# A change to a kernel

A Trainium2 kernel in raw Bass. Each change is traced through the code before it is run; then its result is given, and at the end why.

## The inputs

From the reference program:

~~~python
kernel_name = 'mk_decoder_preln_d1_seqx_r4_104d21'
~~~

The reference program's inputs, by name, type and shape:

~~~text
x: float32 [8, 512, 256]
ctx_1024: float32 [8, 512, 256]
mask_BxSxS2_ik1: int32 [8, 512, 512]
L0_attn_ln_g: float32 [256]
L0_attn_ln_b: float32 [256]
L0_attn_w_qkvb: float32 [256, 1024]
L0_attn_b_qkvb: float32 [1024]
L0_attn_w_out: float32 [256, 256]
L0_attn_b_out: float32 [256]
L0_xattn_gamma: float32 [256]
L0_xattn_beta: float32 [256]
L0_ffn_ln_g: float32 [256]
L0_ffn_ln_b: float32 [256]
L0_ffn_w1: float32 [1024, 256]
L0_ffn_w2: float32 [256, 1024]
~~~

## The kernel

This version passes the check below. Parts that the changes do not touch are left out, as marked.

~~~python
import math
from contextlib import ExitStack
import numpy as np
import concourse.bass as bass
from concourse import mybir
F32 = mybir.dt.float32
BF16 = mybir.dt.bfloat16
I32 = mybir.dt.int32
ALU = mybir.AluOpType
ACT = mybir.ActivationFunctionType
AX = mybir.AxisListType
P = 128
B, S, D = 8, 512, 256
NH, HD = 16, 16
NW = S // P
NT = B * NW
DC = D // P
FF = 1024
FC = FF // P
# ... lines 20 to 26 stand in the diff
LN_EPS = 1e-5
NORM_EPS = 1e-6
NEG = -9000000000000000.0
ROUND = 12582912.0
BITS = 31
BLOCK = (18, 17)
SAMPLES, SAMPLE, SAMPLE_EVERY = (5, 8), (48, 96), (48, 256)
EDGES = 4
KEPT = 64
ROUNDS = (5, 4)
# ... lines 37 to 41 left out
X_GROUPS = [(0, 2), (2, 8), (8, 14), (14, NCK)]
# ... lines 43 to 45 left out
ORDER = [(0, 0), (0, 1), (0, 2), (1, 0), (1, 1), (1, 2), (0, 3), (1, 3)] + [(b, w) for b in range(2, B) for w in range(NW)]
# ... lines 47 to 84 left out
class Chain:
    def __init__(self, engine, sem):
        self.engine, self.sem, self.k = engine, sem, 0
    def issue(self, instruction):
        self.k += 1
        instruction.then_inc(self.sem, 1)
        return self.k
    def need(self, place):
        self.engine.wait_ge(self.sem, place)
    def __call__(self, instruction):
        self.need(self.issue(instruction))
    def restart(self):
        self.engine.sem_clear(self.sem)
        self.k = 0
def decoder(nc, x, ctx, mask, ln_g, ln_b, w_qkvb, b_qkvb, w_out, b_out, x_gamma, x_beta,
# ... lines 100 to 105 left out
    with ExitStack() as stack:
        def sb(name, shape, dt=F32):
            return stack.enter_context(nc.sbuf_tensor(name, shape, dt))
        def sem(name):
            return stack.enter_context(nc.semaphore(name))
# ... lines 111 to 124 left out
        half = sb("half", [P, NH])[:, :]
# ... lines 126 to 138 left out
        nparity = sb("nparity", [P, 2])
# ... lines 140 to 151 left out
        wraw = [arena[:, k * 2 * FF:(k + 1) * 2 * FF].rearrange("p (c n) -> p c n", c=(FC, DC)[k]) for k in range(2)]
        at[0] = after_loads
        cbuf = take(NH * 48)
# ... lines 155 to 157 left out
        attn = [take(NH * P) for _ in range(2)]
        PR = take(1920)
        third = at[0]
        G2, G3, G4 = take(512), take(512), take(128)
        prod = take(1024)
        PF = [PR[:, 0:1024], take(1024)]
# ... lines 164 to 171 stand in the diff
        nT += [take(D).rearrange("p (c t) -> p c t", c=DC) for _ in range(2)]
        mixed_s = take(D)
        assert at[0] <= ARENA - NT * D, at[0]
        for c0, m0 in ((third, third + NW * D), (betas_at, betas_at + 4 * CW + NH * P)):
            ctx_s.append(arena[:, c0:c0 + NW * D].rearrange("p (k n) -> p k n", k=NW))
# ... lines 177 to 183 left out
        posm = [kexp_flat[:, k * S:(k + 1) * S] for k in range(2)]
        xg_s, xb_s, fg_s, fb_s = (sexp_flat[:, k * D:(k + 1) * D] for k in range(4))
# ... lines 186 to 195 left out
        padded = take_work(9 * 2 * CW).rearrange("p (r z) -> p r z", z=2 * CW)
        kq = [padded[:, 2 * k + 1, :] for k in range(4)]
        wo_s = take_work(DC * D).rearrange("p (c n) -> p c n", c=DC)
        utm = take_work(2 * CW)
        kt = take_work(CW)
# ... lines 201 to 205 left out
        nrm = [take_work(NH) for _ in range(3)]
        at[0] = 0
        cand = take_work(NT * FF // SEG * 8)
        cand2 = take_work(2 * FF)
        absb = [cand2[:, k * FF:(k + 1) * FF] for k in range(2)]
        habs = [cand2[:, k * D:(k + 1) * D] for k in range(8)]
        gq = [t.bitcast(BF16) for t in (cand, cand2)]
        third_block = at[0]
        hq = [take_work(FF // 2).bitcast(BF16) for _ in range(2)]
        hqT = [take_work(FF // 2).bitcast(BF16) for _ in range(2)]
        assert at[0] == third_block + 2 * FF
        gq.append(work[:, third_block:at[0]].bitcast(BF16))
# ... lines 218 to 223 stand in the diff
        def a_few(n, dt=F32):
            spare_at[0] += n
            assert spare_at[0] <= NT * FF // SEG * 2
            return spare[:, spare_at[0] - n:spare_at[0]].bitcast(dt)
        counts, steps, bounds, tops = a_few(EDGES), a_few(EDGES + 1), a_few(3), a_few(8)
        chosen = a_few(3 * EDGES).rearrange("p (a n) -> p a n", a=3)
        edge_i = a_few(EDGES + 1, I32)
        edge = edge_i.bitcast(F32)
# ... lines 232 to 264 left out
        ps = [stack.enter_context(nc.psum_tensor(f"ps{k}", [P, 512], F32)) for k in range(4)]
        psG = stack.enter_context(nc.psum_tensor("psG", [P, 1024], F32))
        psX = stack.enter_context(nc.psum_tensor("psX", [P, 512], F32))
        psY = stack.enter_context(nc.psum_tensor("psY", [P, 512], F32))
        psT = [psG[:, 0:512], psG[:, 512:1024]]
        psO = [psX[:, 0:D], psY[:, 0:D]]
        tok_ps = [ps[3], psX, psY]
        psS, psR = ps[3], [psX, psY]
        (consts, dve, pool_own, tern_ready, tern_T, tern_out, abs_ready, abs_sum,
         stat_ready, biases_ready, factors_ready, rounded, bounded, x_sums) = [sem(n) for n in (
             "consts dve pool_own tern_ready tern_T tern_out abs_ready abs_sum "
             "stat_ready biases_ready factors_ready rounded bounded x_sums").split()]
        w_in, vec_in, vec_T, vec_ready, wo_in, wraw_in, const_in = (
# ... lines 278 to 289 stand in the diff
                             "xn_T").split()]
        att_masked, xb_ready, seeded, half_masked, pool_chain = (sem(n) for n in "att_masked xb_ready seeded half_masked pool_chain".split())
        ctx_in = [sem(f"ctx_in{k}") for k in range(4)]
        (ctx_T, ctxT_ready, q_ready, q_T, qT_ready, logit_mm, logit_ready, prob_ready,
         prob_T, probT_ready, pv_ready, y_ready) = [sem(n) for n in (
             "ctx_T ctxT_ready q_ready q_T qT_ready logit_mm logit_ready prob_ready "
             "prob_T probT_ready pv_ready y_ready").split()]
        (hq_ready, hq_T, hqT_ready, up_mm, act_own, gabs,
         gr_ready, gc_ready, ga_ready, gd_ready, down_mm, out_ready, stored) = [sem(n) for n in (
             "hq_ready hq_T hqT_ready up_mm act_own gabs "
             "gr_ready gc_ready ga_ready gd_ready down_mm out_ready stored").split()]
        yn_ready, hr_ready, hs_ready, tok_mm, picked, cand_ready = [sem(n) for n in "yn_ready hr_ready hs_ready tok_mm picked cand_ready".split()]
        mixed_out, key_copied = sem("mixed_out"), sem("key_copied")
        last_known, q_early, att_moments, hid_moments, last_moments, xbeta_late = [
            sem(n) for n in "last_known q_early att_moments hid_moments last_moments xbeta_late".split()]
        (means_known, squares_known, q_known, yn_known, hn_known, hn_ready, xbeta_ready, y_scaled, x2_ready, h_scaled,
# ... lines 306 to 312 stand in the diff
        slow_whole = [sem(f"slow_whole{k}") for k in range(2)]
        slow_own = [sem(f"slow_own{k}") for k in range(2)]
        scale_ready = [sem(f"scale_ready{k}") for k in range(2)]
        C = 2
        block = stack.enter_context(nc.Block())
# ... lines 318 to 336 left out
        def load_x(engine, k, b):
            first, last = X_GROUPS[k]
            rows = x[b:b + 1, first * CT:last * CT, :].rearrange("a (n t) d -> t (a n) d", t=CT)
            engine.dma_start(xc[b * CT:(b + 1) * CT, first:last, :], rows).then_inc(x_in[k], 16)
        @block.sync
        def _(sp):
# ... lines 343 to 358 left out
            for j in range(NCK):
# ... lines 360 to 364 left out
                if j == NCK - 2:
                    sp.wait_ge(ret_mm, NCK)
                    for t, vec in ((xg_s, x_gamma), (xb_s, x_beta), (fg_s, f_g), (fb_s, f_b)):
                        sp.dma_start(t[:, :], everywhere(vec)).then_inc(const_in, 16)
                if j == NCK - 1:
                    sp.wait_ge(u_done, NCK)
                    context(2)
                sp.wait_ge(x_done, j + 1)
                for b in range(B):
                    sp.dma_start(xs[c * CT:(c + 1) * CT, w * B + b, :], xc[b * CT:(b + 1) * CT, j, :]).then_inc(xs_in[w], 16)
            sp.wait_ge(o_mm, NCK)
# ... lines 376 to 386 left out
        def _(pool):
            G = nc.gpsimd
            G.memset(ident[:, :], 0.0).then_inc(pool_own, 1)
            G.memset(block16[:, :], -1.0).then_inc(pool_own, 1)
            G.memset(ones[:, :], 1.0).then_inc(consts, 1)
            pool.wait_ge(pool_own, 2)
            blocks = block16[:, :].rearrange("p (h i) -> p h i", h=NH // DC)
            G.affine_select(out=blocks, in_=blocks, compare_op=ALU.is_ge, fill=0.0, base=0,
                            pattern=[[-HD, NH // DC], [0, HD]], channel_multiplier=1).then_inc(pool_own, 1)
            pool.wait_ge(pool_own, 3)
            G.affine_select(out=blocks, in_=blocks, compare_op=ALU.is_ge, fill=0.0, base=HD - 1,
                            pattern=[[HD, NH // DC], [0, HD]], channel_multiplier=-1).then_inc(consts, 1)
            G.affine_select(out=ident[:, :], in_=ident[:, :], compare_op=ALU.not_equal, fill=1.0,
                            base=0, pattern=[[-1, P]], channel_multiplier=1).then_inc(consts, 1)
            pool.wait_ge(consts, 3)
            G.tensor_copy(ident_b[:, :], ident[:, :]).then_inc(consts, 1)
# ... lines 403 to 413 stand in the diff
            def mask_attention(j):
                pool.wait_ge(att_out, 4 * (j + 1))
                keys = attn[j % 2].rearrange("p (h t) -> p h t", h=NH)
                G.affine_select(out=keys, in_=keys, compare_op=ALU.is_ge, fill=0.0, base=0,
                                pattern=[[0, NH], [1, P]], channel_multiplier=-1).then_inc(half_masked, 1)
                pool.wait_ge(half_masked, j + 1)
                pairs = attn[j % 2].rearrange("p (h b t) -> p h b t", h=NH, t=CT)
                G.affine_select(out=pairs, in_=pairs, compare_op=ALU.is_ge, fill=0.0, base=0,
                                pattern=[[0, NH], [-CT, B], [0, CT]], channel_multiplier=1).then_inc(att_masked, 1)
            own = Chain(pool, pool_chain)
            def key_norms(m):
# ... lines 425 to 429 left out
                G.tensor_copy(rn_wide.rearrange("p (h d) -> p h d", d=HD),
                              root.rearrange("p (h a) -> p h a", a=1).broadcast_to([P, NH, HD])).then_inc(rn_ready, 1)
            def x_added(j):
                pool.wait_ge(mixed_out, j + 1)
                pool.wait_ge(xb_ready, j + 1)
                G.tensor_tensor(xc[:, j, :], xc[:, j, :], mixed_s, ALU.add).then_inc(x_done, 1)
# ... lines 436 to 439 left out
            def row_norms(w):
                cols = slice(w * B, (w + 1) * B)
# ... lines 442 to 444 left out
                G.tensor_tensor(qs[:, cols], qs[:, cols], qr[:, cols], ALU.mult).then_inc(q_known, 1)
# ... lines 446 to 462 left out
            for j in range(NCK):
                pool.wait_ge(u_done, j + 1)
# ... lines 465 to 503 left out
            def roots(first, end, root, gain, floor, shift, ready):
# ... lines 505 to 507 left out
                G.tensor_tensor(shift[:, first:end], s1[:, first:end], root[:, first:end], ALU.mult).then_inc(ready, 1)
# ... lines 509 to 539 left out
            for i in range(2, NB):
                quantised(i)
        @block.scalar
        def _(act):
            A = nc.scalar
# ... lines 545 to 558 stand in the diff
                A.activation(upd.rearrange("p (h t) -> p h t", t=CT),
                             cbuf.rearrange("p (h s) -> p h s", s=48)[:, :, 0:CT], ACT.Copy).then_inc(upd_out, 1)
            def updates_turned(j):
                act.wait_ge(uT_mm, j + 1)
                act.wait_ge(o_mm, j)
                for e in range(2):
# ... lines 565 to 578 stand in the diff
                    act.wait_ge(o_mm, j - 1)
                A.activation(attn[j % 2][:, r * 512:(r + 1) * 512], ps[(2, 0)[r % 2]][:, :], ACT.Copy).then_inc(att_out, 1)
            def keys(m):
                act.wait_ge(k_mm, m + 1)
                act.wait_ge(n_mm, m)
# ... lines 584 to 588 left out
                last.then_inc(kraw_ready, 1)
            def key_sums_out(m):
                act.wait_ge(n_mm, m + 1)
                act.wait_ge(rn_ready, m)
                A.activation(nrm[0], ps[1][:, 0:NH], ACT.Copy, scale=-1.0).then_inc(seeded, 1)
            def key_copied_out(m):
                act.wait_ge(k_ready, m + 1)
                A.activation(ps[1][:, CW:2 * CW], kq[m % 4][:, 0:CW], ACT.Copy).then_inc(key_copied, 1)
            def mixed_copied(j):
                act.wait_ge(w_mm, j + 1)
                act.wait_ge(x_done, j)
                A.activation(mixed_s, ps[2][:, 0:D], ACT.Copy).then_inc(mixed_out, 1)
            def outputs_turned(j):
                act.wait_ge(o_mm, j + 1)
                act.wait_ge(w_mm, j)
                A.activation(oT.rearrange("p (h t) -> p h t", t=CT),
                             psR[j % 2][:, :].rearrange("p (h k t) -> p h k t", k=2, t=CT)[:, :, 1], ACT.Copy, scale=-1.0).then_inc(oT_ready, 1)
            def queries(m):
# ... lines 607 to 610 left out
                last.then_inc(dq_ready, 1)
            def betas(m):
# ... lines 613 to 616 left out
                last.then_inc(beta_ready, 1)
            def scaled_by_feature(m):
# ... lines 619 to 622 left out
                last.then_inc(nT_ready, 1)
            def queries_by_parity(j):
                act.wait_ge(att_mm, 4 * j)
                act.wait_ge(dq_ready, j + 1)
# ... lines 627 to 629 left out
                last.then_inc(qe_ready, 1)
            def normed_x(i):
# ... lines 632 to 634 left out
                A.activation(xn[i % 2][:, :], xc[:, i, :], ACT.Identity,
                             bias=mean[:, i:i + 1], scale=scale1[:, i:i + 1]).then_inc(xn_ready, 1)
            def residual(j):
                act.wait_ge(xn_ready, j + 1)
                A.activation(xc[:, j, :], xc[:, j, :], ACT.Identity,
                             bias=shift1[:, j:j + 1], scale=rstd[:, j:j + 1]).then_inc(xr_ready, 1)
            x_moments = Chain(act, x_sums)
            def input_sums(k):
                first = 8 + 3 * k
# ... lines 644 to 651 left out
            def input_squares(k):
                first = 8 + 3 * k
                for i in range(first, first + 3):
                    x_moments.need(x_moments.k - 1)
                    x_moments.issue(A.activation(scrap[i % 2], xc[:, i, :], ACT.Square, bias=mean[:, i:i + 1],
                                                 accum_out=rstd[:, i:i + 1]))
            def weights_summed(p):
# ... lines 659 to 662 left out
                A.activation(w1q[:, 0:2, :].rearrange("p c n -> p (c n)"), wraw_piece(p), ACT.Abs,
                             accum_out=wabs[:, p:p + 1]).then_inc(abs_ready, 1)
# ... lines 665 to 699 left out
            def row_squares(i):
# ... lines 701 to 703 left out
                A.activation(scrap[i % 2], xs[:, i, :], ACT.Square, bias=qs[:, i:i + 1],
                             accum_out=s2[:, i:i + 1]).then_inc(squares_known, 1)
# ... lines 706 to 735 left out
            def query(n):
# ... lines 737 to 747 left out
                A.activation(xn[k % 2][:, :], xs[:, i, :], ACT.Identity, bias=qs[:, i:i + 1],
                             scale=qr[:, i:i + 1]).then_inc(q_ready, 1)
            def early_query(i):
                act.wait_ge(q_known, i // B + 1)
                A.activation(y[:, i, :], xs[:, i, :], ACT.Identity, bias=qs[:, i:i + 1],
                             scale=qr[:, i:i + 1]).then_inc(q_early, 1)
# ... lines 754 to 758 left out
            def softmax(n):
# ... lines 760 to 762 left out
                A.activation(prob[n % 2], logit[n % 2], ACT.Exp, bias=nmax[n % 4], scale=-1.0,
                             accum_out=psumr[n % 4]).then_inc(prob_ready, 1)
            def probabilities_turned(n):
# ... lines 766 to 768 left out
                A.activation(probT[n % 2], ps[prob_bank(n)][:, :], ACT.Copy).then_inc(probT_ready, 1)
            def attended_normed(n):
# ... lines 771 to 773 left out
                A.activation(y[:, i, :], y[:, i, :], ACT.Identity, bias=shift1[:, n:n + 1],
                             scale=rstd[:, n:n + 1]).then_inc(yn_ready, 1)
            def hidden_normed(n):
# ... lines 777 to 779 left out
                A.activation(y[:, i, :], xs[:, i, :], ACT.Identity, bias=shift1[:, n:n + 1],
                             scale=scale1[:, n:n + 1]).then_inc(hn_ready, 1)
# ... lines 782 to 790 left out
            def exists(i):
                return 0 <= i < NCK
# ... lines 793 to 797 left out
            act.wait_ge(consts, 1)
# ... lines 799 to 817 left out
            act.wait_ge(consts, CONSTS)
            early_tiles = iter(range(2 * B))
            for j in range(NCK + 1):
                m = j + 3
                if exists(j - 1):
                    updates_out(j - 1)
                if j >= 1 and exists(j + 1):
                    key_copied_out(j + 1)
                if j >= 1 and exists(j):
                    state(j)
                if exists(j - 1):
                    updates_turned(j - 1)
                if exists(j):
# ... lines 831 to 838 stand in the diff
                    query_turned(2)
                    context_whole(1, 0)
                    context_whole(1, 1)
                    softmax(0)
                if exists(j):
# ... lines 844 to 849 left out
                if exists(m + 2):
                    normed_x(m + 2)
                if exists(j):
# ... lines 853 to 937 left out
            def scaled(u):
                A.activation(gT[:, u * FF:(u + 1) * FF], gT[:, u * FF:(u + 1) * FF], ACT.Copy,
                             scale=sq_s[:, 1:2], bias=ROUND).then_inc(gr_ready, 1)
# ... lines 941 to 953 left out
        def _(v):
# ... lines 955 to 1029 left out
            def solve(j, between):
# ... lines 1031 to 1034 left out
                for t in range(1, CT):
# ... lines 1036 to 1042 left out
                    elif t % 4 == 2:
                        a = t // 4
                        part = prod[:, 0:NH * 8].rearrange("p (h t s) -> p h t s", t=2, s=4)
# ... lines 1046 to 1054 left out
                    else:
                        n, a = (8, 0) if t == 8 else (4, t // 8)
                        src = far if n == 8 else g2h[:, :, a].rearrange("p h (t s) -> p h t s", s=4)
                        part = prod[:, 0:NH * n * n].rearrange("p (h t s) -> p h t s", t=n, s=n)
# ... lines 1059 to 1062 left out
                        if n == 8:
                            mult.then_inc(far_used, 1)
                            v.wait_ge(far_used, j + 1)
# ... lines 1066 to 1073 left out
            def keys_normed(m):
                v.wait_ge(rn_T, m + 1)
                if m >= 2:
                    v.wait_ge(kraw_ready, min(m + 2, NCK))
                key = kq[m % 4][:, 0:CW]
                V.tensor_tensor(key, key, turned_norms_bank(m), ALU.mult).then_inc(k_ready, 1)
            def updates_turned(j):
                v.wait_ge(s_mm, j)
                for half in range(2):
                    V.transpose(utm[:, half * CW:(half + 1) * CW],
                                cbuf.rearrange("p (b s) -> p b s", s=96)[:, 4 * half:4 * half + 4, 0:64]).then_inc(ut_ready, 1)
# ... lines 1085 to 1088 left out
            def scale_near(m):
                v.wait_ge(g2_mm, m + 1)
                v.wait_ge(beta_ready, m + 1)
# ... lines 1092 to 1096 left out
            def scale_pairs(m):
# ... lines 1098 to 1100 left out
                V.tensor_tensor(g3[:, :, 1, 2], psG[:, 768:896].rearrange(odd, a=2)[:, :, 1],
                                bt.rearrange("p (q t) -> p q t", t=4)[:, :, 3], ALU.mult).then_inc(pre2, 1)
            def fold_near(m):
                v.wait_ge(pre2, m + 1)
# ... lines 1105 to 1112 left out
            def far_products(m):
                v.wait_ge(k_ready, m + 1)
# ... lines 1115 to 1118 left out
                V.tensor_tensor(PF[m % 2].rearrange("p (q t s) -> p q t s", t=8, s=8),
                                over_s(later_keys(m, 16)[:, :, 8:16], 8), over_t(key[:, :, 0:8], 8), ALU.mult).then_inc(prod1, 1)
            def near_products(m):
                v.wait_ge(g2_mm, m)
                v.wait_ge(k_ready, m + 1)
                if m >= 2:
                    v.wait_ge(key_copied, m - 1)
                for n, first in ((4, 1024), (2, 1536)):
                    key = kq[m % 4][:, 0:CW].rearrange("p (q t) -> p q t", t=2 * n)
                    V.tensor_tensor(PR[:, first:first + 16 * 8 * n].rearrange("p (q t s) -> p q t s", t=n, s=n),
# ... lines 1129 to 1147 stand in the diff
                v.wait_ge(upd_out, m)
                for f in range(DC):
                    heads = slice(f * B, (f + 1) * B)
                    last = V.scalar_tensor_tensor(C16[:, heads],
                                                  psR[m % 2][:, :].rearrange("p (h k t) -> p h k t", k=2, t=CT)[:, heads, 0],
                                                  bcol[:, 2 * DC + f:2 * DC + f + 1],
                                                  beta[m % 4].rearrange("p (h t) -> p h t", t=CT)[:, heads], ALU.add, ALU.mult)
                last.then_inc(c_ready, 1)
                v.wait_ge(c_ready, m + 1)
            def aggregated(first, end, known):
                for n in range(first, end):
# ... lines 1159 to 1215 left out
            def exists(i):
                return 0 <= i < NCK
            for e, floor in enumerate((LN_EPS, LN_EPS * LN_EPS)):
                own(V.memset(floors[:, e, :], floor))
            v.wait_ge(consts, 1)
# ... lines 1221 to 1229 left out
            v.wait_ge(consts, CONSTS)
# ... lines 1231 to 1249 left out
            for j in range(NCK + 1):
                if j == 0:
                    solve(0, {4: ((keys_normed, 1), (far_products, 1)), 8: ((near_products, 1),)})
                elif exists(j):
                    solve(j, {})
                if exists(j) and j < NCK - 1:
                    updates_turned(j)
                if j == NCK:
                    masked(0)
                    masked(1)
# ... lines 1260 to 1272 stand in the diff
                if exists(j + 2):
                    far_products(j + 2)
                    near_products(j + 2)
                if exists(j + 1):
                    fold_near(j + 1)
                if exists(j + 1):
# ... lines 1279 to 1339 left out
            def narrowed(k, n_cand, hi, lo):
                values, n_kept = cand[:, 0:n_cand], n_cand // KEPT * 8
                c_f = c_i[:, :].bitcast(F32)
                for s in range(SAMPLES[k]):
                    first = s * SAMPLE_EVERY[k]
                    done = own.issue(V.max(ranks[:, 8 * s:8 * s + 8], cand[:, first:first + SAMPLE[k]]))
                own.need(done)
                V.tensor_reduce(acc2[:, 0:1], ranks[:, 0:8 * SAMPLES[k]].rearrange("p (s e) -> p s e", e=8)[:, :, 7:8],
                                AX.XY, ALU.add).then_inc(part[k], 1)
                if k == 0:
                    own.issue(V.memset(ones_b, 1.0))
# ... lines 1351 to 1353 left out
                    own.issue(V.tensor_scalar(low_places, places, float(hi - lo), None, ALU.add))
                own(V.tensor_scalar(steps, places[:, 0:EDGES + 1], -2.0, float(1 << BLOCK[k]), ALU.add, ALU.mult))
                v.wait_ge(whole[k], 1)
                own(V.tensor_scalar(guess, psX[:, 0:1], 1.0 / (P * SAMPLES[k]), None, ALU.mult))
                own(V.tensor_scalar(guess_i, guess.bitcast(I32), BLOCK[k], None, ALU.logical_shift_right))
# ... lines 1359 to 1367 stand in the diff
                own.issue(V.scalar_tensor_tensor(chosen[:, 0, :], total, float(hi), edge[:, 0:EDGES], ALU.is_ge, ALU.mult))
                own.issue(V.scalar_tensor_tensor(chosen[:, 1, :], total, float(hi), edge[:, 1:EDGES + 1], ALU.is_ge, ALU.mult))
                own.need(copied)
                own(V.scalar_tensor_tensor(chosen[:, 2, :], total, float(hi), chosen[:, 2, :], ALU.is_lt, ALU.mult))
                own(V.tensor_reduce(bounds, chosen, AX.X, ALU.max))
                own.issue(V.tensor_scalar(wanted, bounds[:, 2:3], -1.0, float(hi), ALU.mult, ALU.add))
                own(V.scalar_tensor_tensor(cand2[:, 0:n_cand], values, bounds[:, 1:2], values, ALU.is_lt, ALU.mult))
                for s in range(n_cand // KEPT):
# ... lines 1376 to 1383 left out
                for r in range(ROUNDS[k]):
# ... lines 1385 to 1387 left out
                    for e in range(3):
                        V.tensor_scalar(marks[e][:, 0:n_kept], kept_k, trial[r % 2][:, e:e + 1], None, ALU.is_ge, ALU.add,
                                        accum_out=shares[:, e:e + 1]).then_inc(part[k], 1)
# ... lines 1391 to 1419 left out
            def in_last_block(k, kept_k):
                n_kept = kept_k.shape[1]
                V.tensor_scalar(marks[0][:, 0:n_kept], kept_k, upper, None, ALU.is_ge, ALU.add,
                                accum_out=shares[:, 0:1]).then_inc(part[k], 1)
                own(V.scalar_tensor_tensor(cand2[:, 0:n_kept], kept_k, upper, kept_k, ALU.is_lt, ALU.mult))
                own(V.max(tops, cand2[:, 0:n_kept]))
                V.tensor_tensor(top2[:, 1:2], top2[:, 1:2], tops[:, 2:3], ALU.max).then_inc(part[k], 1)
                v.wait_ge(whole[k], 3 + ROUNDS[k])
# ... lines 1428 to 1432 left out
                V.tensor_reduce(row3[0:1, 0:2], at_place, AX.X, ALU.max).then_inc(part[k], 1)
                v.wait_ge(whole[k], 4 + ROUNDS[k])
                own.issue(V.tensor_copy(v_i.bitcast(F32), psX[:, 0:1]))
                own(V.tensor_copy(lowv, psX[:, 1:2]))
            def at_found(k, kept_k, hi, lo):
                n_kept = kept_k.shape[1]
                V.tensor_scalar(marks[0][:, 0:n_kept], kept_k, two[:, 0:1], None, ALU.is_ge, ALU.add,
                                accum_out=shares[:, 0:1]).then_inc(part[k], 1)
                own(V.scalar_tensor_tensor(cand2[:, 0:n_kept], kept_k, two[:, 0:1], kept_k, ALU.is_lt, ALU.mult))
                V.tensor_reduce(tops[:, 0:1], cand2[:, 0:n_kept], AX.X, ALU.max).then_inc(part[k], 1)
                v.wait_ge(whole[k], 3 + ROUNDS[k])
                own.issue(V.tensor_scalar(keep_i, psX[:, 3 * P:3 * P + 1], float(hi - lo), wanted, ALU.add, ALU.is_ge))
                V.tensor_reduce(row3[0:1, 0:2], psX[0:1, 0:2 * P].rearrange("p (a n) -> p a n", a=2), AX.X,
                                ALU.max).then_inc(part[k], 1)
                v.wait_ge(whole[k], 4 + ROUNDS[k])
                own(V.tensor_copy(two[:, 1:2], psX[:, 0:1]))
                V.copy_predicated(two[:, 1:2], keep_i, two[:, 0:1]).then_inc(found, 1)
                v.wait_ge(found, 1)
                own(V.tensor_tensor(flag[:, k:k + 1], psX[:, 1:2], two[:, 1:2], ALU.is_ge))
# ... lines 1452 to 1454 left out
            def quantile(k, src, per_part, n_cand, negative_reach):
                lo, hi, wlo, whi = quantile_ranks(per_part * P)
                kept_k = narrowed(k, n_cand, hi, lo)
                if k == 0:
                    in_last_block(k, kept_k)
                    own(V.tensor_tensor(flag[:, k:k + 1], psX[:, 2:3], lowv[:, :], ALU.is_ge))
                else:
# ... lines 1462 to 1468 stand in the diff
                    n_chunk = per_part // FF
                    def in_all(what):
                        slow(V.memset(cnt[:, :], 0.0))
                        with v.Fori(0, n_chunk) as c:
# ... lines 1473 to 1475 left out
                            if what == "count":
                                slow(V.tensor_scalar(absb[1][:, :], absb[0][:, :], c_i[:, :].bitcast(F32), None,
                                                     ALU.is_ge, ALU.add, accum_out=acc[:, :]))
# ... lines 1479 to 1544 left out
        def _(pe):
            M = nc.tensor
            def ternary_sums():
                pe.wait_ge(abs_ready, 8)
                pe.wait_ge(far_used, 12)
                M.matmul(psG[:, 896:904], ones[:, :], wabs[:, :], start=True, stop=True).then_inc(abs_sum, 1)
            def weights_turned(q):
                if q == 0:
                    pe.wait_ge(tern_ready, 8)
                for r in range(8):
                    if q < 2:
                        bank, block = ps[q][:, :], w1q[:, r, q * P:(q + 1) * P]
                    else:
                        bank, block = psT[q - 2], w2q[:, r % 2, (4 * (q - 2) + r // 2) * P:(4 * (q - 2) + r // 2 + 1) * P]
# ... lines 1559 to 1570 stand in the diff
                pe.wait_ge(att_out, 4 * (j + 1))
                pe.wait_ge(mixed_out, j)
                for f in range(DC):
                    last = M.transpose(update_bank(j)[:, f * P:(f + 1) * P], upd[:, f * P:(f + 1) * P], ident[:, :])
                last.then_inc(uT_mm, 1)
            def near_gram(m):
                pe.wait_ge(prod2, m + 1)
                if m >= 1:
                    pe.wait_ge(far_used, m)
                M.matmul(psG[:, 0:512], block16[:, :], PR[:, 1024:1536], start=True, stop=True)
                M.matmul(psG[:, 512:896], block16[:, :], PR[:, 1536:1920], start=True, stop=True).then_inc(g2_mm, 1)
            def far_gram(m, f):
                pe.wait_ge(prod1, m + 1)
                pe.wait_ge(pre2, m + 1)
                M.matmul(psG[:, f * 512:(f + 1) * 512], block16[:, :], PF[m % 2][:, f * 512:(f + 1) * 512],
                         start=True, stop=True).then_inc(g1_mm, 1)
            def retrieval(m):
# ... lines 1588 to 1602 stand in the diff
                pe.wait_ge(k_ready, m)
                if m == 14:
                    pe.wait_ge(factors_ready, 1)
                for f in range(DC):
                    last = M.transpose(turned_norms_bank(m)[:, f * P:(f + 1) * P], rn_wide[:, f * P:(f + 1) * P], ident[:, :])
                last.then_inc(rn_T, 1)
            def attention(j, r):
                if r == 0:
                    pe.wait_ge(qe_ready, j + 1)
                    pe.wait_ge(ust_ready, j)
                elif r == 1:
                    pe.wait_ge(nT_ready, min(j + 4, NCK))
                else:
                    pe.wait_ge(att_out, 4 * j + r - 1)
                rows = slice(32 * r, 32 * r + 32)
# ... lines 1618 to 1621 left out
            def project(out, m, s, sem):
                for f in range(DC):
                    first = s * D + f * P
# ... lines 1625 to 1627 left out
                last.then_inc(sem, 1)
            def queries(m):
                pe.wait_ge(dq_ready, m)
                pe.wait_ge(nT_ready, m + 1)
# ... lines 1632 to 1637 left out
            def values(m):
                into = psR[m % 2][:, :].rearrange("p (f b k t) -> p f k b t", f=DC, k=2, t=CT)
                for f in range(DC):
                    first = 2 * D + f * P
# ... lines 1642 to 1644 left out
                if m == 0:
                    last.then_inc(ret_mm, 1)
            def key_sums(m):
                pe.wait_ge(kraw_ready, m + 1)
# ... lines 1649 to 1652 left out
            def outputs(j):
                pe.wait_ge(ust_ready, j + 1)
                pe.wait_ge(att_masked, j + 1)
                into = psR[j % 2][:, :].rearrange("p (f b k t) -> p f k b t", f=DC, k=2, t=CT)
                for f in range(DC):
                    for e in range(2):
                        for r in range(4):
                            at_ = r * 512 + (2 * f + e) * P
                            cols = slice(f * P + 32 * r, f * P + 32 * r + 32)
# ... lines 1662 to 1665 left out
            def mixed(j, m):
                if m < NCK:
                    pe.wait_ge(dq_ready, m + 1)
                else:
                    pe.wait_ge(att_out, min(4 * (j + 2), 4 * NCK))
# ... lines 1671 to 1697 left out
            def query(n):
                if n in EARLY:
                    pe.wait_ge(q_early, len(EARLY))
                    rows = y[:, ORDER[n][1] * B + ORDER[n][0], :]
                else:
                    k = LATE.index(n)
                    pe.wait_ge(q_ready, k + 1)
                    rows = xn[k % 2][:, :]
# ... lines 1706 to 1710 left out
            def logits(n):
# ... lines 1712 to 1714 left out
                if n == 0:
                    pe.wait_ge(k_ready, NCK)
                elif n == 2:
                    pe.wait_ge(ust_ready, NCK)
# ... lines 1719 to 1723 left out
            def probabilities(n):
                pe.wait_ge(prob_ready, n + 1)
                if n == 1:
                    pe.wait_ge(mixed_out, NCK)
# ... lines 1728 to 1744 left out
            def exists(i):
                return 0 <= i < NCK
            pe.wait_ge(consts, 1)
            for _ in range(30):
                M.matmul(psX[:, 0:P], ones[:, :], ones[:, :], start=True, stop=True)
            pe.wait_ge(consts, 4)
            pe.wait_ge(vec_in, 48)
            M.transpose(ps[2][:, 0:6 * DC], vector_rows, ident[0:6 * DC, 0:6 * DC]).then_inc(vec_T, 1)
# ... lines 1753 to 1765 left out
            values(0)
            near_gram(0)
            queries(2)
            betas(2)
            norms_turned(1)
            keys(2)
            key_sums(2)
            turn(3)
            pe.wait_ge(consts, CONSTS)
            pe.wait_ge(wo_in, 32)
            for j in range(NCK + 1):
                m = j + 3
                if exists(j - 1):
                    if j - 1 < NCK - 1:
                        state(j - 1)
                if j >= 1 and exists(j + 3):
                    turn(j + 3)
                if j >= 2 and exists(j):
                    pe.wait_ge(oT_ready, j - 1)
                    pe.wait_ge(c_ready, j - 1)
                    values(j)
                if exists(j - 1):
                    updates_turned(j - 1)
                if j >= 1 and exists(j):
                    retrieval(j)
                if j >= 1 and exists(j + 2):
                    pe.wait_ge(prod2, j + 2)
# ... lines 1793 to 1811 left out
                if exists(m):
                    pe.wait_ge(att_out, 4 * j + 3)
# ... lines 1814 to 1816 left out
                    pe.wait_ge(att_out, 4 * j + 4)
                elif exists(j + 1):
                    pe.wait_ge(att_out, 4 * j + 3)
# ... lines 1820 to 1824 left out
                if j < NCK <= m:
                    pe.wait_ge(att_out, 4 * j + 4)
# ... lines 1827 to 1855 left out
            def combine(part_s, whole_s):
                with pe.Fori(0, BITS + 1) as r:
                    pe.wait_ge(part_s, r + 1)
                    M.matmul(psX[:, 0:1], ones[:, :], acc2[:, 0:1], start=True, stop=True).then_inc(whole_s, 1)
                pe.wait_ge(part_s, BITS + 2)
                for c in range(2):
                    last = M.transpose(psX[0:1, c * P:(c + 1) * P], acc2[:, c:c + 1], ident[:, :])
                last.then_inc(whole_s, 1)
                pe.wait_ge(part_s, BITS + 3)
                M.matmul(psX[:, 0:2], ones[0:1, :], row2b[0:1, :], start=True, stop=True).then_inc(whole_s, 1)
# ... lines 1866 to 1886 stand in the diff
            weights_turned(0)
            weights_turned(1)
            quantile(0)
            def turned(i):
# ... lines 1891 to 1894 left out
                for c in range(DC):
                    for r in range(4):
                        last = M.transpose(bank[:, (c * 4 + r) * P:(c * 4 + r + 1) * P],
# ... lines 1898 to 1907 left out
            def up_by_token(i, f):
                n, r, half = i * FC + f, f // 2, f % 2
                if n >= 3:
                    pe.wait_ge(picked, n - 2)
                for c in range(DC):
                    first = c * 512 + r * P
# ... lines 1914 to 1931 left out
            for n in range(NT):
# ... lines 1933 to 1937 left out
                for f in range(FC):
                    first = f * 512 + r * P
# ... lines 1940 to 1957 left out
~~~

## The check

Each version is built for the chip and then run in the instruction-level simulator with its race detector on. The run must end, and the outputs must be finite and agree with the reference within bounds. A version can fail by a data race, a semaphore race, a deadlock, NaN or inf, wrong values, a read of memory that it has not written, or a refusal by the build. The simulator fills memory that was never written with NaN and refuses most reads of bytes that still belong to an earlier tile.

## Change 1, to the kernel above

~~~diff
--- before.py
+++ after.py
@@ -20,7 +20,7 @@
 CT = 16
 NCK = S // CT
 CW = NH * CT
-CONSTS = 16
+CONSTS = 15
 SEED = float(0x5F3759DF)
 SEG = 128
 H_SEG = 256
@@ -164,8 +164,8 @@
         red = take(128)
         assert at[0] - third >= NW * (D + S)
         sexp_flat, kexp_flat, wq_flat = take(NH * P), take(NH // 2 * P), take(DC * 4 * D)
-        sexp = sexp_flat.rearrange("p (h n) -> p h n", h=NH)
-        kexp = kexp_flat.rearrange("p (b n) -> p b n", b=NH // 2)
+        scopy = sexp_flat[:, 0:NH * 2 * HD].rearrange("p (h n) -> p h n", h=NH)
+        zeros = kexp_flat[:, 0:NH * 2 * HD]
         wq_s = wq_flat.rearrange("p (c n) -> p c n", c=DC)
         bb_s = take(D)
         block16 = take(P)
@@ -218,6 +218,8 @@
         spare = take_work(NT * FF // SEG * 2)
         kept, ranks, ones_b = spare[:, 0:256], spare[:, 256:320], spare[:, 320:384].bitcast(BF16)
         edge_marks = cand2.bitcast(mybir.dt.uint8)
+        block_marks = [half[:, k * 2 * FF:(k + 1) * 2 * FF] for half in gq[1:3] for k in range(2)]
+        edges_counted = (EDGES, 1)
         marks = [edge_marks[:, 4096 + 256 * e:4352 + 256 * e] for e in range(3)]
         w1t = take_work(DC * FF // 2).bitcast(BF16).rearrange("p (c n) -> p c n", c=DC)
         spare_at = [384]
@@ -278,12 +280,12 @@
             sem(n) for n in "w_in vec_in vec_T vec_ready wo_in wraw_in const_in".split())
         x_in = [sem(f"x_in{k}") for k in range(len(X_GROUPS))]
         xs_in = [sem(f"xs_in{k}") for k in range(4)]
-        (u_done, ut_ready, far_used, pre2, prod1, prod2, sexp_dve, kt_ready, rn_ready, k_ready, c_ready, x_done) = [
-            sem(n) for n in ("u_done ut_ready far_used pre2 prod1 prod2 sexp_dve kt_ready rn_ready k_ready c_ready "
+        (u_done, ut_ready, far_used, pre2, prod1, prod2, kt_ready, rn_ready, k_ready, c_ready, x_done) = [
+            sem(n) for n in ("u_done ut_ready far_used pre2 prod1 prod2 kt_ready rn_ready k_ready c_ready "
                              "x_done").split()]
-        (sexp_act, upd_out, ust_ready, kexp_ready, att_out, kraw_ready, oT_ready, dq_ready, beta_ready, nT_ready, qe_ready,
+        (state_copied, upd_out, ust_ready, att_out, kraw_ready, oT_ready, dq_ready, beta_ready, nT_ready, qe_ready,
          xn_ready, xr_ready) = [sem(n) for n in (
-             "sexp_act upd_out ust_ready kexp_ready att_out kraw_ready oT_ready dq_ready beta_ready nT_ready qe_ready "
+             "state_copied upd_out ust_ready att_out kraw_ready oT_ready dq_ready beta_ready nT_ready qe_ready "
              "xn_ready xr_ready").split()]
         (s_mm, uT_mm, g1_mm, g2_mm, ret_mm, rn_T, att_mm, k_mm, q_mm, beta_mm, n_mm, o_mm, w_mm, xn_T) = [
             sem(n) for n in ("s_mm uT_mm g1_mm g2_mm ret_mm rn_T att_mm k_mm q_mm beta_mm n_mm o_mm w_mm "
@@ -306,7 +308,7 @@
          h_ready, h_last, habs_ready, cand_taken) = [sem(n) for n in (
              "means_known squares_known q_known yn_known hn_known hn_ready xbeta_ready y_scaled x2_ready h_scaled "
              "h_ready h_last habs_ready cand_taken").split()]
-        found = sem("found")
+        found, edge_marked, marks_summed = sem("found"), sem("edge_marked"), sem("marks_summed")
         part = [sem(f"part{k}") for k in range(2)]
         whole = [sem(f"whole{k}") for k in range(2)]
         slow_part = [sem(f"slow_part{k}") for k in range(2)]
@@ -403,11 +405,10 @@
             G.memset(cbuf, 0.0).then_inc(consts, 1)
             for k in range(5):
                 G.memset(padded[:, 2 * k, :], 0.0).then_inc(consts, 1)
-            G.memset(kexp.rearrange("p b n -> p (b n)"), 0.0).then_inc(consts, 1)
-            G.memset(sexp.rearrange("p h n -> p (h n)"), 0.0).then_inc(consts, 1)
+            G.memset(zeros, 0.0).then_inc(consts, 1)
             G.memset(ust.rearrange("p e n -> p (e n)"), 0.0).then_inc(consts, 1)
             G.memset(G3, 0.0).then_inc(consts, 1)
-            pool.wait_ge(consts, 14)
+            pool.wait_ge(consts, 13)
             g3 = G3.rearrange("p (q t s) -> p q t s", t=2, s=4)
             for t in range(2):
                 G.memset(g3[:, :, t, 2 + t], 1.0).then_inc(consts, 1)
@@ -545,14 +546,12 @@
             def state(j):
                 act.wait_ge(s_mm, j)
                 for heads in (slice(0, NH // 2), slice(NH // 2, NH)):
-                    for r in range(2, 4):
-                        rows = slice(32 * r, 32 * r + 32)
-                        for e in range(2):
-                            cols = slice(32 * r + HD * e, 32 * r + HD * e + HD)
-                            last = A.activation(sexp[rows, heads, cols],
-                                                psS[rows, :].rearrange("p (h n) -> p h n", n=32)[:, heads, HD * e:HD * e + HD],
-                                                ACT.Copy, scale=nparity[rows, e:e + 1])
-                    last.then_inc(sexp_act, 1)
+                    for e in range(2):
+                        cols = slice(HD * e, HD * e + HD)
+                        last = A.activation(scopy[:, heads, cols],
+                                            psS[:, :].rearrange("p (h n) -> p h n", n=2 * HD)[:, heads, cols],
+                                            ACT.Copy, scale=nparity[:, e:e + 1])
+                    last.then_inc(state_copied, 1)
             def updates_out(j):
                 act.wait_ge(u_done, j + 1)
                 act.wait_ge(uT_mm, j)
@@ -565,14 +564,6 @@
                     last = A.activation(ust[:, e, :].rearrange("p (h e d) -> p e h d", e=2, d=HD)[:, e],
                                         update_bank(j)[:, 0:D].rearrange("p (h e d) -> p e h d", e=2, d=HD)[:, e], ACT.Copy)
                 last.then_inc(ust_ready, 1)
-            def keys_spread(j):
-                act.wait_ge(kt_ready, j + 1)
-                act.wait_ge(s_mm, j)
-                for r in range(4):
-                    rows = slice(32 * r, 32 * r + 32)
-                    last = A.activation(kexp[rows, :, 32 * r:32 * r + 32],
-                                        kt[rows, :].rearrange("p (b n) -> p b n", n=32), ACT.Copy)
-                last.then_inc(kexp_ready, 1)
             def attention_out(j, r):
                 act.wait_ge(att_mm, 4 * j + r + 1)
                 if r == 0 and j >= 1:
@@ -831,8 +822,6 @@
                     queries_by_parity(j)
                 if j >= 1 and exists(j + 3):
                     scaled_by_feature(j + 3)
-                if exists(j) and j < NCK - 1:
-                    keys_spread(j)
                 if j >= 1 and exists(j + 2):
                     key_sums_out(j + 2)
                 if j == NCK:
@@ -1129,19 +1118,8 @@
                                     over_s(later_keys(m, 2 * n)[:, :, n:2 * n], n), over_t(key[:, :, 0:n], n), ALU.mult)
                 key = kq[m % 4][:, 0:CW].rearrange("p (q t) -> p q t", t=2)
                 V.tensor_tensor(PR[:, 1792:1920], later_keys(m, 2)[:, :, 1], key[:, :, 0], ALU.mult).then_inc(prod2, 1)
-            def state(j):
-                v.wait_ge(s_mm, j)
-                v.wait_ge(ret_mm, j)
-                for heads in (slice(0, NH // 2), slice(NH // 2, NH)):
-                    for r in range(2):
-                        rows = slice(32 * r, 32 * r + 32)
-                        last = V.tensor_tensor(sexp[rows, heads, 32 * r:32 * r + 32],
-                                               psS[rows, :].rearrange("p (h n) -> p h n", n=32)[:, heads],
-                                               block16[rows, 32 * r:32 * r + 32].rearrange("p (a n) -> p a n", a=1).broadcast_to([32, NH // 2, 32]),
-                                               ALU.mult)
-                    last.then_inc(sexp_dve, 1)
             def keys_turned(m):
-                v.wait_ge(kexp_ready, m)
+                v.wait_ge(s_mm, m)
                 V.transpose(kt, kq[m % 4][:, 0:CW]).then_inc(kt_ready, 1)
             def start_chunk(m):
                 v.wait_ge(ret_mm, m + 1)
@@ -1260,13 +1238,12 @@
                     least(0)
                     masked(2)
                     least(1)
-                if exists(j + 1) and j + 1 < NCK - 1:
-                    keys_turned(j + 1)
                 if exists(j + 2):
                     keys_normed(j + 2)
                 if exists(j + 1):
                     scale_near(j + 1)
-                    state(j + 1)
+                    if j + 1 < NCK - 1:
+                        keys_turned(j + 1)
                     if j == 11:
                         ternary_factors()
                     scale_pairs(j + 1)
@@ -1359,9 +1336,15 @@
                 own(V.tensor_scalar(guess_f, guess_i, float(1 << BLOCK[k]), float(1 << BLOCK[k]), ALU.mult, ALU.max))
                 own(V.tensor_scalar(edge_i, steps, guess_f, None, ALU.add))
                 for e in range(EDGES):
-                    V.tensor_scalar(edge_marks[:, e * n_cand:(e + 1) * n_cand], values, edge[:, e:e + 1], None,
-                                    ALU.is_ge, ALU.add, accum_out=counts[:, e:e + 1]).then_inc(part[k], 1)
+                    if k == 0:
+                        V.tensor_scalar(edge_marks[:, e * n_cand:(e + 1) * n_cand], values, edge[:, e:e + 1], None,
+                                        ALU.is_ge, ALU.add, accum_out=counts[:, e:e + 1]).then_inc(part[k], 1)
+                    else:
+                        V.tensor_scalar(block_marks[e], values, edge[:, e:e + 1], None, ALU.is_ge).then_inc(edge_marked, 1)
                 own(V.tensor_reduce(top2[:, 1:2], values.rearrange("p (s e) -> p s e", e=8)[:, :, 7:8], AX.XY, ALU.max))
+                if k == 1:
+                    v.wait_ge(marks_summed, 1)
+                    V.tensor_copy(counts, psY[:, 0:EDGES]).then_inc(part[k], 1)
                 v.wait_ge(whole[k], 2)
                 total = psX[:, 0:EDGES]
                 copied = own.issue(V.tensor_copy(chosen[:, 2, :], total))
@@ -1462,7 +1445,7 @@
                     at_found(k, kept_k, hi, lo)
                 V.scalar_tensor_tensor(flag2[:, k:k + 1], lowv[:, :], negative_reach, flag[:, k:k + 1],
                                        ALU.is_le, ALU.max).then_inc(part[k], 1)
-                v.wait_ge(part[k], EDGES + 3 * ROUNDS[k] + 5)
+                v.wait_ge(part[k], edges_counted[k] + 3 * ROUNDS[k] + 5)
                 left_out = v.value_load(flag2[0:1, k:k + 1])
                 with v.If(left_out > 0):
                     slow = Chain(v, slow_own[k])
@@ -1559,12 +1542,17 @@
                     last = M.transpose(bank.bitcast(BF16)[:, r * P:(r + 1) * P], block, ident_b[:, :])
                 last.then_inc(tern_T, 1)
             def state(j):
-                pe.wait_ge(kexp_ready, j + 1)
+                pe.wait_ge(kt_ready, j + 1)
+                if j == 0:
+                    pe.wait_ge(ut_ready, 1)
+                    M.matmul(psS[:, :], zeros[:, 0:P], zeros, start=True, stop=True)
                 for b in range(NH // 2):
                     if b % 4 == 0:
                         pe.wait_ge(ut_ready, 2 * j + 1 + b // 4)
-                    last = M.matmul(psS[:, b * 64:b * 64 + 64], kexp[:, b, :], utm[:, b * 64:b * 64 + 64],
-                                    start=j == 0 and b == 0, stop=True, skip_group_check=True)
+                    for r in range(4):
+                        rows = slice(32 * r, 32 * r + 32)
+                        last = M.matmul(psS[rows, b * 64:b * 64 + 64], kt[rows, b * 32:b * 32 + 32],
+                                        utm[rows, b * 64:b * 64 + 64], start=False, stop=True, skip_group_check=True)
                 last.then_inc(s_mm, 1)
             def updates_turned(j):
                 pe.wait_ge(upd_out, j + 1)
@@ -1588,15 +1576,16 @@
                 pe.wait_ge(k_ready, m + 1)
                 pe.wait_ge(dq_ready, m + 1)
                 first = 2 * (m % 4)
-                rows = padded[:, first:first + 3, :].rearrange("p z (k h t) -> p h z k t", k=2, t=CT)
+                streams = padded[:, first:first + 3, :].rearrange("p z (k h t) -> p h z k t", k=2, t=CT)
                 into = psR[m % 2][:, :].rearrange("p (h k t) -> p h k t", k=2, t=CT)
                 for h in range(NH):
                     if h % (NH // 2) == 0:
-                        pe.wait_ge(sexp_dve, 2 * m - 1 + h // (NH // 2))
-                        pe.wait_ge(sexp_act, 2 * m - 1 + h // (NH // 2))
+                        pe.wait_ge(state_copied, 2 * m - 1 + h // (NH // 2))
                     a, b = 1 if h == 0 else 0, 2 if h == NH - 1 else 3
-                    last = M.matmul(into[:, h - 1 + a:h - 1 + b], sexp[:, h, :], rows[:, h, a:b],
-                                    start=False, stop=True, skip_group_check=True)
+                    for r in range(4):
+                        rows = slice(32 * r, 32 * r + 32)
+                        last = M.matmul(into[rows, h - 1 + a:h - 1 + b], scopy[rows, h, :], streams[rows, h, a:b],
+                                        start=False, stop=True, skip_group_check=True)
                 last.then_inc(ret_mm, 1)
             def norms_turned(m):
                 pe.wait_ge(rn_ready, m + 1)
@@ -1866,21 +1855,28 @@
             def quantile(k):
                 pe.wait_ge(part[k], 1)
                 M.matmul(psX[:, 0:1], ones[:, :], acc2[:, 0:1], start=True, stop=True).then_inc(whole[k], 1)
-                pe.wait_ge(part[k], 1 + EDGES)
+                if k == 1:
+                    for e in range(EDGES):
+                        pe.wait_ge(edge_marked, e + 1)
+                        for c in range(2 * FF // P):
+                            last = M.matmul(psY[:, e:e + 1], block_marks[e][:, c * P:(c + 1) * P], ones_b[:, 0:1],
+                                            start=c == 0, stop=c == 2 * FF // P - 1)
+                    last.then_inc(marks_summed, 1)
+                pe.wait_ge(part[k], 1 + edges_counted[k])
                 M.matmul(psX[:, 0:EDGES], ones[:, :], counts, start=True, stop=True).then_inc(whole[k], 1)
                 for r in range(ROUNDS[k]):
-                    pe.wait_ge(part[k], 4 + EDGES + 3 * r)
+                    pe.wait_ge(part[k], 4 + edges_counted[k] + 3 * r)
                     M.matmul(psX[:, 0:3], ones_b, shares[:, 0:3], start=True, stop=True).then_inc(whole[k], 1)
-                pe.wait_ge(part[k], 3 + EDGES + 3 * ROUNDS[k])
+                pe.wait_ge(part[k], 3 + edges_counted[k] + 3 * ROUNDS[k])
                 M.matmul(psX[:, 3 * P:3 * P + 1], ones_b, shares[:, 0:1], start=True, stop=True)
                 columns = (tops[:, 0:1], tops[:, 1:2], top2[:, 1:2]) if k == 0 else (tops[:, 0:1], top2[:, 1:2])
                 for c, column in enumerate(columns):
                     last = M.transpose(psX[0:1, c * P:(c + 1) * P], column, ident[:, :])
                 last.then_inc(whole[k], 1)
                 kept_busy(ps[3], 2)
-                pe.wait_ge(part[k], 4 + EDGES + 3 * ROUNDS[k])
+                pe.wait_ge(part[k], 4 + edges_counted[k] + 3 * ROUNDS[k])
                 M.matmul(psX[:, 0:len(columns)], ones[0:1, :], row3[0:1, 0:len(columns)], start=True, stop=True).then_inc(whole[k], 1)
-                pe.wait_ge(part[k], EDGES + 3 * ROUNDS[k] + 5)
+                pe.wait_ge(part[k], edges_counted[k] + 3 * ROUNDS[k] + 5)
                 left_out = pe.value_load(flag2[0:1, k:k + 1])
                 with pe.If(left_out > 0):
                     combine(slow_part[k], slow_whole[k])
~~~

### Trace

1. Inventory, in order.
 - `CONSTS` 16→15.
 - `sexp`/`kexp` become `scopy` (512 columns of `sexp_flat`) and `zeros` (512 columns of `kexp_flat`).
 - `block_marks` (four bf16 blocks in `gq[1]`, `gq[2]`) and `edges_counted = (4, 1)` are new.
 - Semaphores: `sexp_dve`, `kexp_ready` go, `sexp_act` becomes `state_copied`, `edge_marked` and `marks_summed` come.
 - Pool loses one memset; its wait drops 14→13.
 - ScalarE `state` covers all partitions; `keys_spread` goes.
 - VectorE `state` goes; `keys_turned` waits on `s_mm` and moves after `scale_near`.
 - `narrowed` with k=1 writes marks; PE sums them in psY.
 - PE `state` and `retrieval` use four 32×32 tiles.
 - Waits on `part` use `edges_counted[k]`.

2. Constants. Increments on `consts`: ones, block16, ident, ident_b make 4; cbuf 5; five padded rows 10; `zeros` 11; ust 12; G3 13; two G3 memsets 15. `wait_ge(consts, 13)` falls exactly after G3's memset, and `CONSTS` = 15 is the total.

3. Is `scopy` read where nothing wrote it? `state` writes `scopy[:, heads, cols]` for both head halves and e=0,1, thus 16 heads × 32 columns × 128 partitions: all 512 columns. Retrieval reads `scopy[rows, h, :]`, 32 columns, so no cell lacks a writer. The scale `nparity[:, e:e+1]` now also serves partitions 0 to 63. Its producer is in omitted lines; it is a [P, 2] tensor and the old code took partitions 64 to 127 of it. The old 0–63 path multiplied by block16's diagonal, which is -1 within a 16-row block, the negative parity that this scale expresses.

4. Algebra of the split matmuls. The old `kexp[rows, b, 32r:32r+32]` was `kt[rows, b*32:...]`, zero elsewhere, so output partitions 32r..32r+31 received only K rows 32r..32r+31. The new tile has exactly that K and M: `psS[rows, b*64:+64]` from `kt[rows, ...]` and `utm[rows, ...]`. Retrieval has the same shape. Operand and output starts are 0, 32, 64, 96, the positions that the Trainium skill's TensorE page allows. Each row tile has its own quadrant of the bank. The PSUM page measures the row-tile collision within one bank × quadrant, and here no two of the four 32-row tiles share a quadrant. It also quotes a broader vendor sentence about row tiles and a bank, but the measured condition is not met.

5. Accumulation of psS. At j=0, `M.matmul(psS[:, :], zeros[:, 0:P], zeros, start=True...)` writes 0 over 128 partitions × 512 columns and sets every bit. All later matmuls have `start=False` and add. `zeros` is written by Pool, and PE has waited for `CONSTS` before its loop. `posm` shares `kexp_flat`; the old code read `kexp` there through state(30), while the new reads end at state(0), so a later overwrite has only more room.

6. Does removing `kexp_ready` leave psS unprotected from state(j) while ScalarE still reads it for state(j)? PE retrieval(j), in iteration j, waits for `state_copied` at `2*m - 1 + h // 8`, values 1 and 2 for m=1, 31 and 32 for m=16, 61 and 62 for m=31. ScalarE gives 2j after state(j). PE state(j) is in iteration j+1, after that retrieval. The read is over. For j=0 nothing was copied; the earlier ps[3] users rest partly on omitted lines, but iteration 0 on PE has `att_out` 4 behind it and `ut_ready` 1 is waited for explicitly.

7. WAR on `scopy`: ScalarE state(j) waits `s_mm >= j`, raised by PE state(j-1) in iteration j, after retrieval(j-1) in iteration j-1. The TensorE page states that matmuls complete in program order, so the retrieval's reads are done.

8. `kt`: `keys_turned(m)` waits `s_mm >= m`, meaning state(m-1), its last reader, has finished. PE state(j) waits `kt_ready >= j+1`. Calls are m=0 (omitted prologue), then j+1 from 1 to 30: 31 increments, and state(30) needs 31. Cycle? VectorE iteration 0 waits `s_mm` 1; state(0) needs `ut_ready` 2, raised by `updates_turned(0)` earlier in that iteration, and `kt_ready` 1. The removed VectorE `state(j+1)` had this very wait at this place, after `scale_near`. No new edge closes a loop.

9. Waits lost with removed blocks. VectorE's `ret_mm >= j+1` in state(j+1) is covered by `start_chunk`, which waits `ret_mm >= m+1`. At the end `s_mm` 31 follows from ret_mm 32, since retrieval(31) needs state_copied 62, hence s_mm 31. ScalarE lost `kt_ready`: could keys(j+3) overwrite `kq[(j-1)%4]` before `keys_turned(j-1)` read it? `k_mm` for j+3 comes from PE in iteration j, after state(j-1), which waited `kt_ready >= j`. Covered. The DMA into `sexp_flat` waits `ret_mm` 32, after the last read of `scopy`.

10. Block marks. `cand2` holds 2048 fp32 words, 4096 bf16: two blocks of 2048. `gq[2]` spans hq and hqT, 2·FF words: two more. For k=1, samples reach 7·256+96 = 1888, consistent with cand's 2048 columns, so a block matches `values`. The comprehension's `half` does not leak over the tensor `half`. Are hq/hqT still in use? They serve the up projection; `cand` is its selected output, so VectorE comes after those products; the omitted ordering lines are not printed.

11. Counting for k=1. PE waits `part` 1, issues `whole` 1, then waits `edge_marked` 1..4. VectorE has what it needs from `whole` 1 to write the marks, then waits `marks_summed`: no cycle. Each column of psY is a 16-step bf16 product with `ones_b`, summing over partitions, with fp32 results up to 2048, exact. A start for e+1 clears bits but not e's finished data. `counts` holds sums by column index; the ones matmul adds all 128, giving the same total. `ones_b` was filled at k=0 and is kept for the shares matmuls.

12. `part` for k=1: 1, then copy 2 = 1 + 1. Rounds wait 5+3r, with three increments each: 2+3 = 5. With R=4: the two of `at_found` reach 16 = 3+1+12, row3 17, flag2 18 = 1+12+5. For k=0, 4 keeps the old numbers. VectorE overwrites cand2 only after `whole` 2, behind `marks_summed`. psY's earlier readers are up-projection picks, which precede the candidates.

13. Operands: `tensor_scalar(..., None, ALU.is_ge)` into bf16 SBUF without an accumulator; a PSUM copy into fp32; legal on VectorE. Semaphore total is unchanged.

14. The riskiest access is the bank psS without `kexp_ready`; `pe.wait_ge(state_copied, 2 * m - 1 + h // (NH // 2))` in the preceding retrieval closes it. The second, psY and hq reuse, rests partly on omitted lines, but no printed line contradicts it. The forecast is a pass.

Verdict before the run: it passes the check (chance of passing: 84 in 100).

### Result

The version passed the check. It also gave the right result on a Trainium2 chip.

## Why change 1 passed

A near version failed with a data race:

~~~text
PsumBankConflict: PSUM bank conflict (core 0): DVE READ(ps3) and the earlier PE WRITE(ps3) both use PSUM bank 3, partitions 0-31, and nothing orders them: the earlier instruction is PE instruction #92 and engine DVE is only synchronized with PE instructions through #83.
Prior Instruction I-9537 :  PE Matmult wait:S[wo_in]>=32 out=[dt.float32@ps3_set:[[512, 128], [1, 512]]] in=[dt.float32@arena_set+19584:[[32768, 128], [1, 512]], dt.float32@arena_set+19584:[[32768, 128], [1, 128]]] start_tensor_calc=True stop_tensor_calc=True tile_size=(128, 128) tile_position=(0, 0) 
[cut]
~~~

From that version to this one:

~~~diff
--- before.py
+++ after.py
@@ -1544,4 +1544,7 @@
             def state(j):
                 pe.wait_ge(kt_ready, j + 1)
+                if j == 0:
+                    pe.wait_ge(ut_ready, 1)
+                    M.matmul(psS[:, :], zeros[:, 0:P], zeros, start=True, stop=True)
                 for b in range(NH // 2):
                     if b % 4 == 0:
@@ -1760,5 +1763,4 @@
             pe.wait_ge(consts, CONSTS)
             pe.wait_ge(wo_in, 32)
-            M.matmul(psS[:, :], zeros[:, 0:P], zeros, start=True, stop=True)
             for j in range(NCK + 1):
                 m = j + 3
~~~

The weakest point is the new clearing matmul on `psS`, which is `ps[3]`. It is a full-bank write, and for j=0 no `state_copied` wait precedes it, because `retrieval` starts at j=1. A line that is enough to keep it right is `pe.wait_ge(ut_ready, 1)` under `if j == 0:`; the repair also moved the matmul from before the loop into `state(0)`, which PE runs in iteration 1. VectorE raises `ut_ready` in `updates_turned(0)`, after `solve(0, ...)`. That solve runs `keys_normed(1)` and then `far_products(1)`, which waits for `k_ready`, so the read of `turned_norms_bank(1)` is complete by then.

The near version issued the same matmul straight after `pe.wait_ge(wo_in, 32)`, before the loop. The message names it: PE #92, `wait:S[wo_in]>=32`, all 128 partitions and 512 columns of ps3. A DVE read of ps3 was ordered only through PE #83. The reading instruction is not printed; it is likely `keys_normed(1)`, though the definition of `turned_norms_bank` is left out. `wo_in` orders a load and says nothing about VectorE.

The deciding rule is in the message and the Trainium skill's PSUM page: two engines on one bank and quadrant need an ordering. The page reports a hardware error for such an overlap; no chip run of the near version is shown. This version gave the right result there.

The trace in hindsight. The forecast was right. Step 6 decided it with "`ut_ready` 1 is waited for explicitly", though it set `att_out` 4, a ScalarE signal, beside it as if equal; of the two, only `ut_ready` comes from VectorE. Step 14 then named `state_copied` as the closing line, which covers j from 1 on and not the clearing write at j=0, the write that raced in the near version, where it stood before the loop. Steps 6, 10 and 12 leaned on left-out lines for the earlier users of ps3, hq and psY; the passing run met no conflict there. The chip result also covers step 4's doubt about row tiles sharing a bank in different quadrants, for this kernel.

To carry over. When a clearing matmul is added to a shared PSUM bank, find the last read of that bank by another engine and check that TensorE knows it complete before the clear, for example by a wait, direct or through another engine's waits, on a semaphore that the read itself or a later compute instruction of that engine raises; a DMA wait nearby that says nothing about that engine, like `wo_in` here, does not serve.
